# A change to a kernel

A Trainium2 kernel in raw Bass. Each change is traced through the code before it is run; then its result is given, and at the end why.

## The inputs

From the reference program:

~~~python
kernel_name = 'mk_decoder_preln_d1_seqx_r8_5eba38'
~~~

The reference program's inputs, by name, type and shape:

~~~text
x: float32 [2, 256, 512]
ctx_4096: float32 [2, 512, 512]
L0_attn_norm_w: float32 [512]
L0_attn_in_proj_w: float32 [18560, 512]
L0_attn_conv_w: float32 [10240, 4]
L0_attn_conv_b: float32 [10240]
L0_attn_dt_bias: float32 [128]
L0_attn_A_log: float32 [128]
L0_attn_Dp: float32 [128]
L0_attn_gnorm_w: float32 [8192]
L0_attn_out_proj_w: float32 [512, 8192]
L0_xattn_x1_scale: float32 [1]
L0_xattn_x1_zp: float32 [1]
L0_xattn_x2_scale: float32 [1]
L0_xattn_x2_zp: float32 [1]
L0_ffn_W: float32 [512, 512]
L0_ffn_b: float32 [512]
L0_ffn_A: float32 [512, 32]
L0_ffn_Bmat: float32 [32, 512]
L0_ffn_LiMEs: float32 [8, 32]
~~~

## The kernel

This version passes the check below. Parts that the changes do not touch are left out, as marked.

~~~python
import concourse.bass as bass
from concourse import mybir
from contextlib import ExitStack
D = 512
B, S = 2, 256
T = B * S
P = 128
TT = T // P
KT = D // P
HEADS, HD, GROUPS = 128, 64, 8
INNER = HEADS * HD
PAIRS = INNER // P
PPG = PAIRS // GROUPS
TAPS = 4
W_IN = 2 * KT * P
W_ALL = W_IN + D
N_PAR = 8
W_ROW = W_ALL + N_PAR
BC_W = 2 * KT * P
BC_ROW = BC_W + 2 * (TAPS + 1)
CTX = 512
EXPERTS, RANK = 8, 32
GATE = RANK + EXPERTS
MJ = S + P
EPS, EPS_RMS, EPS_G = 1e-5, 1e-5, 1e-5
CENTRE = 128.0
ROUND = 1.5 * 2.0 ** 23
OUT_SCALE = 16.0 / RANK
WARM_UP = 40
# ... lines 30 to 32 left out
def build(nc, x_d, ctx_d, wdt_d, dtpar_d, normw_d, wmain_d, wbc_d, quant_d, wffn_d, ffnb_d,
          gate_d, bmat_d, limes_d, limest_d, out_d):
    f32, f32r, bf16 = mybir.dt.float32, mybir.dt.float32r, mybir.dt.bfloat16
    ALU, ACT, AX = mybir.AluOpType, mybir.ActivationFunctionType, mybir.AxisListType
    ds = bass.ds
    with ExitStack() as ctx:
        def sb(name, shape, dt=f32):
            return ctx.enter_context(nc.sbuf_tensor(name, shape, dt))
        def sem(name):
            return ctx.enter_context(nc.semaphore(name))
        cs_dram = nc.dram_tensor("cs_rows", [HEADS, T], f32).ap()
        acc = sb("acc", [P, TT, D])
# ... lines 45 to 51 left out
        wout_hi = sb("wout_hi", [P, 4, D], f32r)
        wout_lo = sb("wout_lo", [P, 4, D], f32r)
        bc_raw = sb("bc_raw", [P, BC_ROW])
# ... lines 55 to 61 left out
        conv_bc = sb("conv_bc", [P, T])
# ... lines 63 to 68 left out
        y_hi = sb("y_hi", [P, 2, T], f32r)
        y_lo = sb("y_lo", [P, 2, T], f32r)
        sq = sb("sq", [P, 2, T])
        sqacc = sb("sqacc", [P, T])
        ms = sb("ms", [P, TT])
        rstd = sb("rstd", [P, TT])
        ident = sb("ident", [P, P])
        causal = sb("causal", [P, MJ])
        ones = sb("ones", [P, 1])
        onesb = sb("onesb", [P, P], bf16)
        half_neg = sb("half_neg", [P, TT])
        dtpar = sb("dtpar", [P, 2])
        negA = sb("negA", [P, 1])
        normw = sb("normw", [P, KT])
        stats = sb("stats", [P, TT, 6])
# ... lines 84 to 90 stand in the diff
        wffn_hi = sb("wffn_hi", [P, 2 * D], f32r)
        wffn_lo = sb("wffn_lo", [P, 2 * D], f32r)
        gate_raw = sb("gate_raw", [P, KT, GATE])
        gate_hi = sb("gate_hi", [P, KT, GATE], f32r)
# ... lines 95 to 105 stand in the diff
        rows = csx[:].rearrange("p r b h m -> p (r b h m)").rearrange("p (n t) -> p n t", t=T)
        wdt = rows[:, 0, :]
        residual = (yg[:, 0, :], yg[:, 1, :], sq[:, 0, :], sq[:, 1, :])
        wdt_hi, wdt_lo = y_hi[:, 0, :], y_lo[:, 0, :]
        dtT, csT = rows[:, 3, :], rows[:, 4, :]
        tmpA, tmpB, tmpC, onesT = rows[:, 1, :], rows[:, 2, :], rows[:, 5, :], v[:]
        qscaled, ctxsum = rows[:, 0:TT, :], rows[:, TT:TT + B, :]
        qT = hidT[:].rearrange("p r t -> p (r t)").bitcast(bf16).rearrange("p (t d) -> p t d", t=TT)
        qround = gate[:].rearrange("p r t -> p (r t)").bitcast(bf16).rearrange("p (t d) -> p t d", t=TT)
        identb = sb("identb", [P, P], bf16)
# ... lines 116 to 122 stand in the diff
        def ctxq(n):
            return ctx_raw[:, n - 1, :].bitcast(bf16)[:, 0:D] if n else ctx_first[:]
        def wffn(k, lower):
            if k < 2:
                return (wbc_lo if lower else wbc_hi)[:, k * D:(k + 1) * D]
            return (wffn_lo if lower else wffn_hi)[:, (k - 2) * D:(k - 1) * D]
        ps_out = ctx.enter_context(nc.psum_tensor("ps_out", [P, TT, D], f32))
        ps_h = ctx.enter_context(nc.psum_tensor("ps_h", [P, T], f32))
        ps_z = ctx.enter_context(nc.psum_tensor("ps_z", [P, T], f32))
        ps_y = ctx.enter_context(nc.psum_tensor("ps_y", [P, T], f32))
        ps_t = ctx.enter_context(nc.psum_tensor("ps_t", [P, T], f32))
        work = (ps_h, ps_z, ps_y, ps_t)
        x_in = [sem(f"x_in{t}") for t in range(TT)]
        wdt_in, pre_in, qpar_in, ctx_in = sem("wdt_in"), sem("pre_in"), sem("qpar_in"), sem("ctx_in")
        cs_out = sem("cs_out")
        w_in = [sem(f"w_in{i}") for i in range(4)]
        csx_in = [sem(f"csx_in{i}") for i in range(2)]
        bc_in, ffn_in, bmat_in, stored = sem("bc_in"), sem("ffn_in"), sem("bmat_in"), sem("stored")
        pre_dve, pre_act, pre_pool, pre_pe = sem("pre_dve"), sem("pre_act"), sem("pre_pool"), sem("pre_pe")
        pe_hid, pe_gate, pe_bc, pe_cb = sem("pe_hid"), sem("pe_gate"), sem("pe_bc"), sem("pe_cb")
        pe_tr, pe_y, pe_out, pe_ss = sem("pe_tr"), sem("pe_y"), sem("pe_out"), sem("pe_ss")
        act_tap, act_hid, act_gate = sem("act_tap"), sem("act_hid"), sem("act_gate")
        act_tapbc, act_bc, act_exp = sem("act_tapbc"), sem("act_bc"), sem("act_exp")
        act_yhi, act_sq = sem("act_yhi"), sem("act_sq")
        dve_conv, dve_convbc, dve_hiddt = sem("dve_conv"), sem("dve_convbc"), sem("dve_hiddt")
        low_win, low_wout, low_wbc, dve_cb = sem("low_win"), sem("low_wout"), sem("low_wbc"), sem("dve_cb")
        dve_m, dve_v, dve_yg, dve_ylo = sem("dve_m"), sem("dve_v"), sem("dve_yg"), sem("dve_ylo")
        dve_ms, dve_acc = sem("dve_ms"), sem("dve_acc")
        pool_win, pool_wout, pool_wbc = sem("pool_win"), sem("pool_wout"), sem("pool_wbc")
# ... lines 152 to 165 stand in the diff
                slot(eng, k, 0, k, True, False)
            with eng.Fori(1, GROUPS - 1) as g:
                for k in range(PPG):
                    slot(eng, PPG * g + k, g, k, False, False)
            for k in range(PPG):
                slot(eng, PPG * (GROUPS - 1) + k, GROUPS - 1, k, False, True)
        block = ctx.enter_context(nc.Block())
        @block.sync
        def _(eng):
            for t in range(TT):
                eng.dma_start(acc[:, t, :], x_d[t // 2, (t % 2) * P:(t % 2 + 1) * P, :]).then_inc(x_in[t], 16)
# ... lines 177 to 179 left out
            eng.dma_start(bc_raw[:], wbc_d[0]).then_inc(bc_in, 16)
# ... lines 181 to 222 left out
        def _(eng):
# ... lines 224 to 283 left out
            def slot(eng, s, g, k, first, last):
# ... lines 285 to 306 left out
                if k == 4:
                    eng.tensor_scalar(wbc_hi[:], bc_raw[:, 0:BC_W], 1.0, 0.0, ALU.mult, ALU.add).then_inc(pool_wbc, 1)
                    lower_bc(g + 2)
                sum_squares(s, g, k, first)
                if k == 1 and not first:
                    eng.wait_ge(dve_ms, g)
                    eng.tensor_tensor(rstd[:], ms[:], half_neg[:], ALU.pow).then_inc(pool_rstd, 1)
            def sum_squares(s, g, k, first):
                if k == 1 or (first and k == 0):
                    return
                eng.wait_ge(act_sq, s)
                if k == 2:
                    if late(g):
                        eng.wait_ge(pe_ss, g)
                    eng.tensor_tensor(sqacc[:], sq[:, 0, :], sq[:, 1, :], ALU.add).then_inc(pool_sq, 1)
                else:
# ... lines 323 to 363 stand in the diff
            eng.activation(wdt_hi, wdt, ACT.Copy).then_inc(pre_act, 1)
            eng.wait_ge(pre_in, 32)
            for k in range(KT):
                eng.wait_ge(pre_pe, k + 1)
                eng.activation(hT_hi[:, k, :], ps_out[:, k, :], ACT.Identity, scale=normw[:, k:k + 1]).then_inc(pre_act, 1)
            eng.wait_ge(pre_dve, DVE_ABS)
            eng.activation(tmpA, tmpA, ACT.Exp, scale=-1.0).then_inc(pre_act, 1)
            eng.activation(negA[:], dtpar[:, 1:2], ACT.Exp).then_inc(pre_act, 1)
            def tap_bc(which, g, bank, out):
                base = BC_W + which * (TAPS + 1)
# ... lines 374 to 376 left out
                eng.activation(out, bank[:], ACT.Identity, bias=bc_raw[:, base + TAPS:base + TAPS + 1],
                               scale=bc_raw[:, base + TAPS - 1:base + TAPS]).then_inc(act_tapbc, 1)
# ... lines 379 to 383 left out
            def tap(s, g, k):
# ... lines 385 to 389 left out
                eng.activation(conv[:], ps_h[:], ACT.Identity, bias=w_raw[:, r4, W_ALL + 4:W_ALL + 5],
                               scale=w_raw[:, r4, W_ALL + 3:W_ALL + 4]).then_inc(act_tap, 1)
# ... lines 392 to 426 left out
            def decays(s, k):
# ... lines 428 to 432 left out
                for b in range(B):
                    for h in range(2):
                        for t, lo, n in ((2 * b, 0, S), (2 * b + 1, S, P)):
                            done = eng.activation(decay[:, r2, b, h, lo:lo + n], csx[:, r2, b, h, lo:lo + n],
                                                  ACT.Exp, bias=cs_own[:, r2, t, h:h + 1])
                done.then_inc(act_exp, 1)
            def hidden(s, k):
                eng.wait_ge(dve_conv, 3 * s + 3)
# ... lines 441 to 443 left out
            def gates(s, k):
                eng.wait_ge(pe_gate, s + 1)
                if late(s - 1):
                    eng.wait_ge(dve_yg, s - 1)
                eng.activation(gate[:, k % 2, :], ps_z[:], ACT.Silu).then_inc(act_gate, 1)
# ... lines 449 to 455 stand in the diff
                q2, q4 = (k - 1) % 2, (k - 1) % 4
                eng.wait_ge(dve_yg, s)
                if late(s - 2):
                    eng.wait_ge(pe_out, s - 2)
                eng.activation(y_hi[:, q2, :], yg[:, q2, :], ACT.Copy,
                               scale=w_raw[:, q4, W_ALL + 6:W_ALL + 7]).then_inc(act_yhi, 1)
                if not (first and k < 3):
                    gs, ks = (g, k - 3) if k >= 3 else (g - 1, k - 3 + PPG)
# ... lines 464 to 532 stand in the diff
        @block.vector
        def _(eng):
            n_pre = [0]
            def pre(ins):
                n_pre[0] += 1
                ins.then_inc(pre_dve, 1)
            for t in range(TT):
                eng.wait_ge(x_in[t], 16)
                pre(eng.bn_stats(stats[:, t, :], acc[:, t, :]))
# ... lines 542 to 604 left out
            def slot(eng, s, g, k, first, last):
# ... lines 606 to 634 left out
                eng.tensor_tensor(decay[:, r2], decay[:, r2], cbm[:].unsqueeze(2).broadcast_to([P, B, 2, MJ]),
                                  ALU.mult).then_inc(dve_m, 1)
# ... lines 637 to 644 left out
            def conv_hidden(s, k):
                eng.wait_ge(act_tap, s + 1)
                convolve(conv[:], ps_h[:], w_raw[:, k % 4, W_ALL:W_ALL + TAPS], dve_conv, 3 * s)
            def constants():
                eng.wait_ge(qpar_in, 16)
                for n in range(2):
                    eng.reciprocal(qinv[:, n:n + 1], qpar[:, 2 * n:2 * n + 1]).then_inc(dve_half, 1)
# ... lines 652 to 660 stand in the diff
                eng.tensor_scalar(x, x, 0.0, 255.0, ALU.max, ALU.min).then_inc(dve_ctx, 1)
                eng.wait_ge(dve_ctx, 2 * k + 1)
                eng.tensor_scalar(ctxq(k), x, ROUND, -(ROUND + CENTRE), ALU.add, ALU.add).then_inc(dve_ctx, 1)
            def scale_hidden(s, k):
# ... lines 665 to 668 left out
                own = dt_tok[:, :, ds(2 * (s - 1), 2)].unsqueeze(3).broadcast_to([P, TT, 2, HD])
                eng.tensor_tensor(hid_dt[:, q2].rearrange("p t (h c) -> p t h c", h=2),
                                  ps_t[:].rearrange("p (t h c) -> p t h c", t=TT, h=2), own,
                                  ALU.mult).then_inc(dve_hiddt, 1)
# ... lines 673 to 685 left out
            def lower_y(s, k):
                q2, q4 = (k - 1) % 2, (k - 1) % 4
                eng.wait_ge(act_yhi, s)
                eng.scalar_tensor_tensor(out=y_lo[:, q2, :], in0=yg[:, q2, :],
                                         scalar=w_raw[:, q4, W_ALL + 6:W_ALL + 7],
                                         in1=y_hi[:, q2, :].bitcast(f32), op0=ALU.mult,
                                         op1=ALU.subtract).then_inc(dve_ylo, 1)
            def mean_squares(g):
                eng.wait_ge(pe_ss, g + 1)
                eng.tensor_scalar(ms[:], ps_t[:, 0:TT], 1.0 / (INNER // GROUPS), EPS_G, ALU.mult,
                                  ALU.add).then_inc(dve_ms, 1)
            def add_group(g):
                eng.wait_ge(pool_rstd, g + 1)
                eng.wait_ge(pe_out, PPG * (g + 1))
                for t in range(TT):
                    add_tile(t)
            def add_tile(t):
                eng.scalar_tensor_tensor(out=acc[:, t, :], in0=ps_out[:, t, :], scalar=rstd[:, t:t + 1],
                                         in1=acc[:, t, :], op0=ALU.mult, op1=ALU.add).then_inc(dve_acc, 1)
            slots(eng, slot)
# ... lines 706 to 776 stand in the diff
                n_mix[0] += 1
                ins.then_inc(mix_dve, 1)
# ... lines 779 to 823 stand in the diff
            eng.wait_ge(mix_act, 2)
            mix(eng.tensor_scalar(sg, sg, 1.0, None, ALU.add))
            settle()
            mix(eng.reciprocal(sg, sg))
# ... lines 828 to 842 stand in the diff
            eng.wait_ge(mix_act, 4)
            mix(eng.tensor_tensor(zst[2 * RANK:3 * RANK, :], zp, zst[0:RANK, :].bitcast(f32), ALU.subtract))
# ... lines 845 to 851 stand in the diff
            def tr(out, src, n=P):
                return nc.tensor.transpose(out, src, ident[:n, :n])
            def keep_up(bank, n):
                for _ in range(n):
                    mm(bank[:, 0:P], identb[:], identb[:], start=True, stop=True)
            eng.wait_ge(pre_pool, 9)
            keep_up(ps_t, WARM_UP)
# ... lines 859 to 892 left out
            def slot(eng, s, g, k, first, last):
# ... lines 894 to 929 left out
                for t in range(TT):
                    done = tr(ps_t[:, t * P:(t + 1) * P], hidT[:, r2, t * P:(t + 1) * P])
# ... lines 932 to 938 left out
            def scan_heads(s, k):
# ... lines 940 to 944 left out
                for b in range(B):
                    for src, lo, n in ((2 * b, 0, S), (2 * b + 1, S, P)):
                        for h in range(2):
                            done = mm(ps_y[h * HD:(h + 1) * HD, (b + 1) * S - n:(b + 1) * S],
# ... lines 949 to 951 left out
            def project_out(s, g, k):
                pair, q2, q4 = (k - 2) % PPG, (k - 2) % 2, (k - 2) % 4
                eng.wait_ge(dve_ylo, s - 1)
                for t in range(TT):
                    if k == 2 and late(TT * g):
                        eng.wait_ge(dve_acc, TT * (g - 1) + t + 1)
                    for n, (y, w) in enumerate(((y_hi, wout_hi), (y_hi, wout_lo), (y_lo, wout_hi))):
                        done = mm(ps_out[:, t, :], y[:, q2, t * P:(t + 1) * P], w[:, q4, :],
                                  start=pair == 0 and n == 0, stop=pair == PPG - 1 and n == 2)
                done.then_inc(pe_out, 1)
            def sum_channels(g):
                eng.wait_ge(pool_sq, (PPG - 1) * (g + 1))
                for t in range(TT):
                    done = mm(ps_t[:, t:t + 1], sqacc[:, t * P:(t + 1) * P], ones[:], start=True, stop=True)
                done.then_inc(pe_ss, 1)
            slots(eng, slot)
# ... lines 968 to 986 stand in the diff
                done.then_inc(c_mm, 1)
            def products(out, lower, upper, t, passes=(0, 1, 2)):
                for n in passes:
                    x, part = ((xT_hi, upper), (xT_hi, lower), (xT_lo, upper))[n]
                    for k in range(KT):
                        mm(out, x[:, t, k * P:(k + 1) * P], part(k), start=n == 0 and k == 0,
                           stop=n == 2 and k == KT - 1)
            def turn_rounded(t):
                eng.wait_ge(q_round, t + 1)
                eng.wait_ge(dve_acc, TT * (GROUPS - 1) + t + 1)
                bank = ps_out[:, t, :].bitcast(bf16)
                for k in range(KT):
# ... lines 999 to 1012 stand in the diff
            def gate_columns(t):
                eng.wait_ge(n_lo, t + 1)
                eng.wait_ge(gate_low, 1)
                n = 0
                for w, x in ((gate_hi, xT_hi), (gate_hi, xT_lo), (gate_lo, xT_hi)):
                    for k in range(KT):
                        done = mm(ps_out[0:GATE, t, 0:P], w[:, k, :], x[:, t, k * P:(k + 1) * P], start=n == 0,
                                  stop=n == 3 * KT - 1)
                        n += 1
# ... lines 1022 to 1070 stand in the diff
            eng.wait_ge(bst_done, 2)
            for t in range(TT):
                mm(work[t][:], zst[:, t * P:(t + 1) * P], bst, start=False, stop=True,
                   skip_group_check=True).then_inc(d_mm, 1)
DVE_VAR = 2 * TT + 2
DVE_H = DVE_VAR + 1 + TT
DVE_HT = DVE_H + KT
DVE_R = DVE_HT + TT + 1
DVE_V = DVE_R + 1
DVE_ABS = DVE_V + 1
DVE_ONEP = DVE_ABS + 1
DVE_CS = DVE_ONEP + 4 + B
# ... lines 1083 to 1091 stand in the diff
    import numpy as np
    a = {k: np.asarray(x) for k, x in i.items()}
    def by_width(w):
        return w.T.reshape(KT, P, -1).transpose(1, 0, 2)
    win, conv_w, conv_b = a["L0_attn_in_proj_w"], a["L0_attn_conv_w"], a["L0_attn_conv_b"]
    gates, hidden = win[:INNER], win[INNER:2 * INNER]
    gn = GROUPS * P
    rows_b, rows_c = win[2 * INNER:2 * INNER + gn], win[2 * INNER + gn:2 * INNER + 2 * gn]
    rows_dt = win[2 * INNER + 2 * gn:]
    wout = a["L0_attn_out_proj_w"].T
# ... lines 1102 to 1149 left out
~~~

## The check

Each version is built for the chip and then run in the instruction-level simulator with its race detector on. The run must end, and the outputs must be finite and agree with the reference within bounds. A version can fail by a data race, a semaphore race, a deadlock, NaN or inf, wrong values, a read of memory that it has not written, or a refusal by the build. The simulator fills memory that was never written with NaN and refuses most reads of bytes that still belong to an earlier tile.

## Change 1, to the kernel above

~~~diff
--- before.py
+++ after.py
@@ -84,7 +84,9 @@
         mv = sb("mv", [P, TT, 2])
         qpar = sb("qpar", [P, 4])
         qinv = sb("qinv", [P, 2])
-        qcon = sb("qcon", [P, 4])
+        qcon = sb("qcon", [P, 6])
+        unround = sb("unround", [P, 1])
+        onesf = sb("onesf", [2, P])
         rowsum = sb("rowsum", [P, TT])
         ctx_raw = sb("ctx_raw", [P, B * CTX // P, D])
         ctx_first = sb("ctx_first", [P, D], bf16)
@@ -95,11 +97,11 @@
         gate_lo = sb("gate_lo", [P, KT, GATE], f32r)
         lnv = sb("lnv", [P, 2, TT])
         lnr = sb("lnr", [P, 2, TT])
+        shiftq = sb("shiftq", [P, TT])
         biasb = sb("biasb", [P, D])
-        odd = sb("odd", [P, 1])
         limes = sb("limes", [EXPERTS, RANK])
         limesT = sb("limesT", [RANK, EXPERTS])
-        ffn_small = sb("ffn_small", [P, 9, TT, EXPERTS])
+        ffn_small = sb("ffn_small", [P, 9, B, EXPERTS])
         ffn_one = sb("ffn_one", [P, 8, TT])
         normed = decay[:].rearrange("p r b h m -> p (r b h m)")[:, 0:TT * D].rearrange("p (t d) -> p t d", t=TT)
         hnorm = w_raw[:, 2:4].rearrange("p r w -> p (r w)")[:, 0:TT * D].rearrange("p (t d) -> p t d", t=TT)
@@ -116,7 +118,7 @@
         xT_hi, xT_lo = wout_hi, wout_lo
         zh = v[0:GATE, :]
         zp = conv[0:RANK, :]
-        wT = conv_bc[0:EXPERTS, :]
+        wT = conv_bc[0:EXPERTS, 0:T // 2]
         bmat = sqacc[0:RANK, :]
         zst = y_hi[0:3 * RANK, 0, :]
         bst = y_lo[0:3 * RANK, 0, :]
@@ -152,14 +154,15 @@
         pool_own, pool_sel = sem("pool_own"), sem("pool_sel")
         pool_sq, pool_rstd = sem("pool_sq"), sem("pool_rstd")
         act_ctx, dve_ctx, dve_half = sem("act_ctx"), sem("dve_ctx"), sem("dve_half")
-        c_mm, c_sum, r_sum, r_add = sem("c_mm"), sem("c_sum"), sem("r_sum"), sem("r_add")
+        c_mm, c_sum, r_sum, out_tile = sem("c_mm"), sem("c_sum"), sem("r_sum"), sem("out_tile")
         bst_done, bstlo_done, gate_split, gate_low = sem("bst_done"), sem("bstlo_done"), sem("gate_split"), sem("gate_low")
+        ffn_split, ffn_low = sem("ffn_split"), sem("ffn_low")
         ln_step, ln_var, ln_root, ln_out = sem("ln_step"), sem("ln_var"), sem("ln_root"), sem("ln_out")
-        q_scaled, q_step, q_round = sem("q_scaled"), sem("q_step"), sem("q_round")
-        q_tr, q_copy, x_shift = sem("q_tr"), sem("q_copy"), sem("x_shift")
+        q_shift, q_scaled, q_whole, q_round = sem("q_shift"), sem("q_scaled"), sem("q_whole"), sem("q_round")
+        q_tr, q_copy = sem("q_tr"), sem("q_copy")
         x_mm, x_add, n_tr, n_hi, n_lo = sem("x_mm"), sem("x_add"), sem("n_tr"), sem("n_hi"), sem("n_lo")
         g_mm, g_copy, bias_add = sem("g_mm"), sem("g_copy"), sem("bias_add")
-        mix_dve, mix_act, mix_pool, mix_pe = sem("mix_dve"), sem("mix_act"), sem("mix_pool"), sem("mix_pe")
+        mix_dve, mix_act, mix_pe = sem("mix_dve"), sem("mix_act"), sem("mix_pe")
         d_mm, y_done, h_turned = sem("d_mm"), sem("y_done"), sem("h_turned")
         def slots(eng, slot):
             for k in range(PPG):
@@ -323,41 +326,22 @@
                     eng.wait_ge(pool_sq, (PPG - 1) * g + k - 2 if k else (PPG - 1) * (g - 1) + PPG - 2)
                     eng.tensor_tensor(sqacc[:], sqacc[:], sq[:, (k - 1) % 2, :], ALU.add).then_inc(pool_sq, 1)
             slots(eng, slot)
-            eng.wait_ge(bc_in, 16 * (GROUPS + 2))
-            eng.tensor_scalar(wffn_hi[:], bc_raw[:, 0:BC_W], 1.0, 0.0, ALU.mult, ALU.add).then_inc(pool_wbc, 1)
             eng.wait_ge(dve_ms, GROUPS)
-            eng.tensor_tensor(rstd[:], ms[:], half_neg[:], ALU.pow).then_inc(pool_rstd, 1)
+            eng.tensor_tensor(rstd[:, 0:1], ms[:, 0:1], half_neg[:, 0:1], ALU.pow).then_inc(pool_rstd, 1)
+            eng.tensor_tensor(rstd[:, 1:TT], ms[:, 1:TT], half_neg[:, 1:TT], ALU.pow).then_inc(pool_rstd, 1)
             def root(r, t):
                 eng.wait_ge(ln_var, TT * r + t + 1)
                 eng.tensor_tensor(lnr[:, r, t:t + 1], lnv[:, r, t:t + 1], half_neg[:, 0:1],
                                   ALU.pow).then_inc(ln_root, 1)
-            def shift(t):
-                eng.wait_ge(c_sum, 2)
-                eng.wait_ge(r_add, t + 1)
-                eng.tensor_tensor(qscaled[:, t, :], qscaled[:, t, :], ctxsum[:, t // 2, :], ALU.add).then_inc(x_shift, 1)
             def add_bias(t):
                 eng.wait_ge(ffn_in, 64)
-                eng.wait_ge(ln_out, TT + t + 1)
+                eng.wait_ge(ln_out, t + 1)
                 eng.tensor_tensor(acc[:, t, :], acc[:, t, :], biasb[:], ALU.add).then_inc(bias_add, 1)
-            for t in range(TT):
-                root(0, t)
-            eng.wait_ge(pool_wbc, GROUPS + 2)
-            eng.tensor_tensor(wffn_lo[:], bc_raw[:, 0:BC_W], wffn_hi[:].bitcast(f32), ALU.subtract).then_inc(low_wbc, 1)
-            eng.wait_ge(gate_split, 1)
-            eng.tensor_tensor(gate_lo[:], gate_raw[:], gate_hi[:].bitcast(f32), ALU.subtract).then_inc(gate_low, 1)
-            shift(0)
-            shift(1)
-            root(1, 0)
-            shift(2)
-            root(1, 1)
-            shift(3)
-            root(1, 2)
-            root(1, 3)
+            for r in range(2):
+                for t in range(TT):
+                    root(r, t)
             for t in range(TT):
                 add_bias(t)
-            eng.wait_ge(mix_dve, MIX_ABS)
-            eng.partition_all_reduce(ffn_one[:, 1, 0:2], ffn_one[:, 0, 0:2], P,
-                                     bass.bass_isa.ReduceOp.max).then_inc(mix_pool, 1)
         @block.scalar
         def _(eng):
             eng.wait_ge(wdt_in, 16)
@@ -449,7 +433,7 @@
             def scale_context(k):
                 if k == 0:
                     eng.wait_ge(ctx_in, 16)
-                    eng.wait_ge(dve_half, 6)
+                    eng.wait_ge(dve_half, 10)
                 eng.activation(ctx_raw[:, k, :], ctx_raw[:, k, :], ACT.Identity, bias=qpar[:, 3:4],
                                scale=qinv[:, 1:2]).then_inc(act_ctx, 1)
             def finish_y(s, g, k, first):
@@ -464,69 +448,76 @@
                     eng.wait_ge(pool_sq, (PPG - 1) * gs + max(ks, 1))
                 eng.activation(sq[:, q2, :], yg[:, q2, :], ACT.Square).then_inc(act_sq, 1)
             slots(eng, slot)
-            finish_y(PAIRS, GROUPS, 0, False)
+            eng.wait_ge(bc_in, 16 * (GROUPS + 2))
+            eng.activation(wffn_hi[:], bc_raw[:, 0:BC_W], ACT.Copy).then_inc(ffn_split, 1)
             eng.wait_ge(ffn_in, 64)
             eng.activation(gate_hi[:], gate_raw[:], ACT.Copy).then_inc(gate_split, 1)
+            finish_y(PAIRS, GROUPS, 0, False)
             def column_sums(b):
                 eng.wait_ge(c_mm, b + 1)
                 eng.wait_ge(act_exp, PAIRS)
-                eng.activation(ctxsum[:, b, :], work[2 + b][:], ACT.Identity, bias=qcon[:, 3:4],
-                               scale=qcon[:, 0:1]).then_inc(c_sum, 1)
-            def shifted(t):
-                eng.wait_ge(x_mm, t + 1)
-                eng.activation(rowsum[:, t:t + 1], ps_out[:, t, D // 2:D // 2 + 1], ACT.Copy,
-                               scale=qcon[:, 1:2]).then_inc(r_sum, 1)
-                eng.wait_ge(r_sum, t + 1)
-                eng.wait_ge(q_round, t + 1)
-                eng.activation(qscaled[:, t, :], work[t][:], ACT.Identity, bias=rowsum[:, t:t + 1]).then_inc(r_add, 1)
+                eng.activation(ctxsum[0:1, b, :], work[2 + b][0:1, :], ACT.Identity, bias=qcon[0:1, 3:4],
+                               scale=qcon[0:1, 0:1]).then_inc(c_sum, 1)
             def scaled(t):
-                eng.wait_ge(ln_out, t + 1)
+                eng.wait_ge(q_shift, t + 1)
                 eng.wait_ge(act_exp, PAIRS)
-                eng.activation(qscaled[:, t, :], normed[:, t, :], ACT.Identity, bias=qpar[:, 1:2],
-                               scale=qinv[:, 0:1]).then_inc(q_scaled, 1)
+                eng.activation(qscaled[:, t, :], acc[:, t, :], ACT.Relu, bias=shiftq[:, t:t + 1],
+                               scale=lnr[:, 0, t:t + 1]).then_inc(q_scaled, 1)
+            def centred(t):
+                eng.wait_ge(q_whole, t + 1)
+                eng.wait_ge(dve_yg, PAIRS)
+                eng.activation(qround[:, t, :], qscaled[:, t, :], ACT.Identity, bias=unround[:]).then_inc(q_round, 1)
             def q_turned(t):
                 eng.wait_ge(q_tr, t + 1)
                 eng.wait_ge(dve_v, PAIRS)
                 eng.activation(qT[:, t, :], ps_out[:, t, :].bitcast(bf16)[:, 0:D], ACT.Copy).then_inc(q_copy, 1)
+            def row_sums(t):
+                eng.wait_ge(x_mm, t + 1)
+                eng.activation(rowsum[:, t:t + 1], ps_out[:, t, D // 2:D // 2 + 1], ACT.Copy,
+                               scale=qcon[:, 5:6]).then_inc(r_sum, 1)
             def n_upper(t):
                 eng.wait_ge(n_tr, t + 1)
                 eng.activation(xT_hi[:, t, :], ps_out[:, t, :], ACT.Copy).then_inc(n_hi, 1)
+            def gate_copy(t):
+                eng.wait_ge(g_mm, t + 1)
+                eng.activation(zh[:, t * P:(t + 1) * P], ps_out[0:GATE, t, 0:P], ACT.Copy).then_inc(g_copy, 1)
             column_sums(0)
             column_sums(1)
             scaled(0)
             scaled(1)
+            centred(0)
             q_turned(0)
             scaled(2)
+            centred(1)
             q_turned(1)
-            shifted(0)
+            row_sums(0)
             scaled(3)
+            centred(2)
             q_turned(2)
-            shifted(1)
+            row_sums(1)
+            centred(3)
             q_turned(3)
-            shifted(2)
-            shifted(3)
+            row_sums(2)
             n_upper(0)
+            row_sums(3)
             n_upper(1)
-            eng.wait_ge(bmat_in, 16)
-            eng.wait_ge(dve_ylo, PAIRS)
-            eng.wait_ge(pe_out, PAIRS)
-            eng.activation(bst[0:RANK, :], bmat, ACT.Copy).then_inc(bst_done, 1)
-            eng.activation(bst[2 * RANK:3 * RANK, :], bmat, ACT.Copy).then_inc(bst_done, 1)
-            def gate_copy(t):
-                eng.wait_ge(g_mm, t + 1)
-                eng.activation(zh[:, t * P:(t + 1) * P], ps_out[0:GATE, t, 0:P], ACT.Copy).then_inc(g_copy, 1)
             gate_copy(0)
             n_upper(2)
             gate_copy(1)
             n_upper(3)
             gate_copy(2)
             gate_copy(3)
+            eng.wait_ge(bmat_in, 16)
+            eng.wait_ge(dve_ylo, PAIRS)
+            eng.wait_ge(out_tile, TT)
+            eng.activation(bst[0:RANK, :], bmat, ACT.Copy).then_inc(bst_done, 1)
+            eng.activation(bst[2 * RANK:3 * RANK, :], bmat, ACT.Copy).then_inc(bst_done, 1)
             eng.wait_ge(mix_dve, MIX_LOGITS)
             eng.activation(ffn_small[:, 3], ffn_small[:, 2], ACT.Exp).then_inc(mix_act, 1)
             eng.wait_ge(mix_dve, MIX_THRESH)
             eng.activation(ffn_small[:, 6], ffn_small[:, 5], ACT.Exp, scale=-2.0).then_inc(mix_act, 1)
-            eng.wait_ge(mix_pe, 2)
-            eng.activation(wT, ps_out[0:EXPERTS, 1, :], ACT.Copy).then_inc(mix_act, 1)
+            eng.wait_ge(mix_pe, 4)
+            eng.activation(wT, ps_out[0:EXPERTS, 1, 0:T // 2], ACT.Copy).then_inc(mix_act, 1)
             eng.wait_ge(mix_dve, MIX_ZP)
             eng.activation(zst[0:RANK, :], zp, ACT.Copy).then_inc(mix_act, 1)
             eng.activation(zst[RANK:2 * RANK, :], zp, ACT.Copy).then_inc(mix_act, 1)
@@ -652,9 +643,13 @@
                     eng.tensor_scalar(qcon[:, n:n + 1], qpar[:, 2 * n + 1:2 * n + 2], -1.0, CENTRE, ALU.mult,
                                       ALU.add).then_inc(dve_half, 1)
                 eng.tensor_tensor(qcon[:, 2:3], qpar[:, 0:1], qpar[:, 2:3], ALU.mult).then_inc(dve_half, 1)
-                eng.wait_ge(dve_half, 5)
+                eng.tensor_tensor(qcon[:, 4:5], qpar[:, 0:1], qpar[:, 0:1], ALU.mult).then_inc(dve_half, 1)
+                eng.memset(unround[:], -(ROUND + CENTRE)).then_inc(dve_half, 1)
+                eng.memset(onesf[:], 1.0).then_inc(dve_half, 1)
+                eng.wait_ge(dve_half, 8)
                 eng.tensor_scalar(qcon[:, 3:4], qcon[:, 0:1], qcon[:, 1:2], float(CTX), ALU.mult,
                                   ALU.mult).then_inc(dve_half, 1)
+                eng.tensor_tensor(qcon[:, 5:6], qcon[:, 1:2], qcon[:, 2:3], ALU.mult).then_inc(dve_half, 1)
             def quantise_context(k):
                 x = ctx_raw[:, k, :]
                 eng.wait_ge(act_ctx, k + 1)
@@ -706,71 +701,79 @@
             scale_hidden(PAIRS, 0)
             combine(PAIRS, 0)
             lower_y(PAIRS, 0)
+            eng.wait_ge(ffn_split, 1)
+            eng.tensor_tensor(wffn_lo[:], bc_raw[:, 0:BC_W], wffn_hi[:].bitcast(f32), ALU.subtract).then_inc(ffn_low, 1)
             eng.wait_ge(pe_ss, GROUPS)
-            eng.tensor_reduce(ms[:], ps_t[:, 0:2 * TT].rearrange("p (n t) -> p t n", t=TT), AX.X, ALU.add).then_inc(dve_half, 1)
-            eng.wait_ge(dve_half, 7)
-            eng.tensor_scalar(ms[:], ms[:], 1.0 / (INNER // GROUPS), EPS_G, ALU.mult, ALU.add).then_inc(dve_ms, 1)
-            eng.tensor_reduce(odd[:], ident[:].rearrange("p (n two) -> p n two", two=2)[:, :, 1], AX.X,
-                              ALU.add).then_inc(dve_half, 1)
-            eng.wait_ge(pool_rstd, GROUPS)
-            eng.wait_ge(pe_out, PAIRS)
-            def variance(r, t):
+            eng.tensor_scalar(ms[:], ps_h[:, 0:TT], 1.0 / (INNER // GROUPS), EPS_G, ALU.mult, ALU.add).then_inc(dve_ms, 1)
+            eng.wait_ge(gate_split, 1)
+            eng.tensor_tensor(gate_lo[:], gate_raw[:], gate_hi[:].bitcast(f32), ALU.subtract).then_inc(gate_low, 1)
+            def last_group(t):
+                eng.wait_ge(out_tile, t + 1)
+                eng.wait_ge(pool_rstd, GROUPS + min(t, 1))
+                add_tile(t)
+                eng.wait_ge(dve_acc, TT * (GROUPS - 1) + t + 1)
+            def moments(r, t):
                 eng.bn_stats(stats[:, t, :], acc[:, t, :]).then_inc(ln_step, 1)
+            def spread(r, t):
                 eng.wait_ge(ln_step, 2 * (TT * r + t) + 1)
                 eng.bn_aggr(mv[:, t, :], stats[:, t, :]).then_inc(ln_step, 1)
                 eng.wait_ge(ln_step, 2 * (TT * r + t) + 2)
-                eng.tensor_scalar(lnv[:, r, t:t + 1], mv[:, t, 1:2], EPS, None, ALU.add).then_inc(ln_var, 1)
-            def norm(r, t):
-                eng.wait_ge(ln_root, TT * r + t + 1)
-                if r:
-                    eng.wait_ge(q_scaled, t + 1)
-                eng.tensor_scalar(normed[:, t, :], acc[:, t, :], mv[:, t, 0:1], lnr[:, r, t:t + 1],
-                                  ALU.subtract, ALU.mult).then_inc(ln_out, 1)
-            def last_group(t):
-                add_tile(t)
-                eng.wait_ge(dve_acc, TT * (GROUPS - 1) + t + 1)
-                variance(0, t)
-            def quantise(t):
+                eng.tensor_scalar(lnv[:, r, t:t + 1], mv[:, t, 1:2], EPS, None if r else qcon[:, 4:5], ALU.add,
+                                  *(() if r else (ALU.mult,))).then_inc(ln_var, 1)
+            def offset(t):
+                eng.wait_ge(ln_root, t + 1)
+                eng.scalar_tensor_tensor(out=shiftq[:, t:t + 1], in0=mv[:, t, 0:1], scalar=lnr[:, 0, t:t + 1],
+                                         in1=qpar[:, 1:2], op0=ALU.mult, op1=ALU.subtract,
+                                         reverse1=True).then_inc(q_shift, 1)
+            def whole(t):
                 eng.wait_ge(q_scaled, t + 1)
-                eng.tensor_scalar(qscaled[:, t, :], qscaled[:, t, :], 0.0, 255.0, ALU.max, ALU.min).then_inc(q_step, 1)
-                eng.wait_ge(q_step, t + 1)
-                eng.tensor_scalar(qround[:, t, :], qscaled[:, t, :], ROUND, -(ROUND + CENTRE), ALU.add,
-                                  ALU.add).then_inc(q_round, 1)
+                eng.tensor_scalar(qscaled[:, t, :], qscaled[:, t, :], 255.0, ROUND, ALU.min, ALU.add).then_inc(q_whole, 1)
             def cross(t):
-                eng.wait_ge(x_shift, t + 1)
-                eng.scalar_tensor_tensor(out=acc[:, t, :], in0=qscaled[:, t, :], scalar=qcon[:, 2:3],
+                eng.wait_ge(x_mm, t + 1)
+                eng.scalar_tensor_tensor(out=acc[:, t, :], in0=work[t][:], scalar=qcon[:, 2:3],
                                          in1=acc[:, t, :], op0=ALU.mult, op1=ALU.add).then_inc(x_add, 1)
                 eng.wait_ge(x_add, t + 1)
-                variance(1, t)
+                moments(1, t)
+                spread(1, t)
+            def norm(t):
+                eng.wait_ge(ln_root, TT + t + 1)
+                eng.tensor_scalar(normed[:, t, :], acc[:, t, :], mv[:, t, 0:1], lnr[:, 1, t:t + 1],
+                                  ALU.subtract, ALU.mult).then_inc(ln_out, 1)
             def n_lower(t):
                 eng.wait_ge(n_hi, t + 1)
                 eng.tensor_tensor(xT_lo[:, t, :], ps_out[:, t, :], xT_hi[:, t, :].bitcast(f32),
                                   ALU.subtract).then_inc(n_lo, 1)
             last_group(0)
+            moments(0, 0)
+            spread(0, 0)
             last_group(1)
-            norm(0, 0)
+            moments(0, 1)
+            offset(0)
+            spread(0, 1)
             last_group(2)
-            norm(0, 1)
-            quantise(0)
+            moments(0, 2)
+            offset(1)
+            spread(0, 2)
+            whole(0)
             last_group(3)
-            norm(0, 2)
-            quantise(1)
-            norm(0, 3)
-            quantise(2)
-            quantise(3)
+            moments(0, 3)
+            offset(2)
+            spread(0, 3)
+            whole(1)
+            offset(3)
+            whole(2)
             cross(0)
+            whole(3)
             cross(1)
-            norm(1, 0)
+            norm(0)
             cross(2)
-            norm(1, 1)
+            norm(1)
             n_lower(0)
             cross(3)
-            norm(1, 2)
+            norm(2)
             n_lower(1)
-            norm(1, 3)
+            norm(3)
             n_lower(2)
-            eng.wait_ge(bst_done, 1)
-            eng.tensor_tensor(bst[RANK:2 * RANK, :], bmat, bst[0:RANK, :].bitcast(f32), ALU.subtract).then_inc(bstlo_done, 1)
             n_lower(3)
             n_mix = [0]
             def mix(ins):
@@ -779,45 +782,41 @@
             def settle():
                 eng.wait_ge(mix_dve, n_mix[0])
             hs, dl, lg, ex, pr, df, sg, wt, ab = (ffn_small[:, i] for i in range(9))
-            wide = [P, TT, EXPERTS]
+            wide = [P, B, EXPERTS]
+            turned_h = ps_out[:, 2, 0:B * EXPERTS].rearrange("p (t e) -> p t e", t=B)
+            turned_d = ps_out[:, 3, 0:B * EXPERTS].rearrange("p (t e) -> p t e", t=B)
+            eng.wait_ge(h_turned, 1)
+            mix(eng.tensor_tensor(hs, turned_h, biasb[:, 0:EXPERTS].unsqueeze(1).broadcast_to(wide), ALU.add))
             eng.wait_ge(mix_pe, 1)
-            eng.wait_ge(h_turned, 1)
-            mix(eng.tensor_tensor(hs, ps_out[:, 2, 0:TT * EXPERTS].rearrange("p (t e) -> p t e", t=TT),
-                                  biasb[:, 0:EXPERTS].unsqueeze(1).broadcast_to(wide), ALU.add))
-            mix(eng.tensor_copy(dl, ps_out[:, 3, 0:TT * EXPERTS].rearrange("p (t e) -> p t e", t=TT)))
-            settle()
-            for n, src in enumerate((hs, dl)):
-                mix(eng.scalar_tensor_tensor(out=(ab, wt)[n], in0=src, scalar=-1.0, in1=src, op0=ALU.mult, op1=ALU.max))
-            settle()
-            for n in range(2):
-                mix(eng.tensor_reduce(ffn_one[:, 2, n:n + 1], (ab, wt)[n], AX.XY, ALU.max))
-            settle()
-            eng.wait_ge(dve_half, 8)
-            mix(eng.tensor_scalar(ffn_one[:, 0, 0:2], ffn_one[:, 2, 0:2], odd[:], None, ALU.mult))
+            mix(eng.tensor_reduce(ffn_one[:, 0, 1:2], turned_d, AX.XY, ALU.max, apply_absolute_value=True))
+            settle()
+            mix(eng.tensor_reduce(ffn_one[:, 0, 0:1], hs, AX.XY, ALU.max, apply_absolute_value=True))
             assert n_mix[0] == MIX_ABS
-            eng.wait_ge(mix_pool, 1)
-            mix(eng.tensor_scalar(ffn_one[:, 3, 0:2], ffn_one[:, 1, 0:2], 1e-6, None, ALU.max))
-            settle()
-            mix(eng.reciprocal(ffn_one[:, 4, 0:2], ffn_one[:, 3, 0:2]))
-            settle()
-            mix(eng.tensor_scalar(hs, hs, ffn_one[:, 4, 0:1], 0.5, ALU.mult, ALU.mult))
-            mix(eng.tensor_scalar(dl, dl, ffn_one[:, 4, 1:2], 0.5, ALU.mult, ALU.mult))
-            settle()
-            mix(eng.tensor_tensor(hs, hs, dl, ALU.add))
-            settle()
-            mix(eng.tensor_reduce(ffn_one[:, 5, :], hs, AX.X, ALU.max))
-            settle()
-            mix(eng.tensor_tensor(lg, hs, ffn_one[:, 5, :].unsqueeze(2).broadcast_to(wide), ALU.subtract))
+            eng.wait_ge(mix_pe, 2)
+            mix(eng.tensor_reduce(ffn_one[0:2, 1, 0:1], ps_out[0:2, 2, D // 2:D // 2 + P], AX.X, ALU.max))
+            settle()
+            mix(eng.tensor_scalar(ffn_one[0:2, 2, 0:1], ffn_one[0:2, 1, 0:1], 1e-6, 2.0, ALU.max, ALU.mult))
+            settle()
+            mix(eng.reciprocal(ffn_one[0:2, 3, 0:1], ffn_one[0:2, 2, 0:1]))
+            settle()
+            mix(eng.tensor_scalar(ffn_one[0:2, 4, 0:2], ident[0:2, 0:2], ffn_one[0:2, 3, 0:1], None, ALU.mult))
+            assert n_mix[0] == MIX_SCALES
+            eng.wait_ge(mix_pe, 3)
+            mix(eng.tensor_copy(ffn_one[:, 5, 0:2], ps_out[:, 3, D // 2:D // 2 + 2]))
+            settle()
+            mix(eng.tensor_scalar(dl, turned_d, ffn_one[:, 5, 1:2], None, ALU.mult))
+            settle()
+            mix(eng.scalar_tensor_tensor(out=lg, in0=hs, scalar=ffn_one[:, 5, 0:1], in1=dl, op0=ALU.mult, op1=ALU.add))
             assert n_mix[0] == MIX_LOGITS
             eng.wait_ge(mix_act, 1)
-            mix(eng.tensor_reduce(ffn_one[:, 6, :], ex, AX.X, ALU.add))
-            settle()
-            mix(eng.reciprocal(ffn_one[:, 7, :], ffn_one[:, 6, :]))
-            settle()
-            mix(eng.tensor_tensor(pr, ex, ffn_one[:, 7, :].unsqueeze(2).broadcast_to(wide), ALU.mult))
-            settle()
-            for t in range(TT):
-                mix(eng.max(ab[:, t, :], pr[:, t, :]))
+            mix(eng.tensor_reduce(ffn_one[:, 6, 0:B], ex, AX.X, ALU.add))
+            settle()
+            mix(eng.reciprocal(ffn_one[:, 7, 0:B], ffn_one[:, 6, 0:B]))
+            settle()
+            mix(eng.tensor_tensor(pr, ex, ffn_one[:, 7, 0:B].unsqueeze(2).broadcast_to(wide), ALU.mult))
+            settle()
+            for b in range(B):
+                mix(eng.max(ab[:, b, :], pr[:, b, :]))
             settle()
             mix(eng.tensor_tensor(df, pr, ab[:, :, 1:2].broadcast_to(wide), ALU.subtract))
             assert n_mix[0] == MIX_THRESH
@@ -828,15 +827,17 @@
             settle()
             mix(eng.tensor_tensor(wt, pr, sg, ALU.mult))
             settle()
-            mix(eng.tensor_reduce(ffn_one[:, 5, :], wt, AX.X, ALU.add))
-            settle()
-            mix(eng.tensor_scalar(ffn_one[:, 5, :], ffn_one[:, 5, :], 1e-9, None, ALU.add))
-            settle()
-            mix(eng.reciprocal(ffn_one[:, 6, :], ffn_one[:, 5, :]))
-            settle()
-            mix(eng.tensor_tensor(wt, wt, ffn_one[:, 6, :].unsqueeze(2).broadcast_to(wide), ALU.mult))
+            mix(eng.tensor_reduce(ffn_one[:, 6, 0:B], wt, AX.X, ALU.add))
+            settle()
+            mix(eng.tensor_scalar(ffn_one[:, 7, 0:B], ffn_one[:, 6, 0:B], 1e-9, None, ALU.add))
+            settle()
+            mix(eng.reciprocal(ffn_one[:, 6, 0:B], ffn_one[:, 7, 0:B]))
+            settle()
+            mix(eng.tensor_tensor(wt, wt, ffn_one[:, 6, 0:B].unsqueeze(2).broadcast_to(wide), ALU.mult))
             assert n_mix[0] == MIX_WT
-            eng.wait_ge(mix_pe, 3)
+            eng.wait_ge(bst_done, 1)
+            eng.tensor_tensor(bst[RANK:2 * RANK, :], bmat, bst[0:RANK, :].bitcast(f32), ALU.subtract).then_inc(bstlo_done, 1)
+            eng.wait_ge(mix_pe, 5)
             mix(eng.scalar_tensor_tensor(out=zp, in0=zh[0:RANK, :], scalar=OUT_SCALE, in1=ps_out[0:RANK, 0, :],
                                          op0=ALU.mult, op1=ALU.mult))
             assert n_mix[0] == MIX_ZP
@@ -845,7 +846,9 @@
             for t in range(TT):
                 eng.wait_ge(d_mm, t + 1)
                 eng.wait_ge(bias_add, t + 1)
-                eng.tensor_tensor(acc[:, t, :], acc[:, t, :], work[t][:], ALU.add).then_inc(y_done, 1)
+                eng.wait_ge(r_sum, t + 1)
+                eng.scalar_tensor_tensor(out=acc[:, t, :], in0=acc[:, t, :], scalar=rowsum[:, t:t + 1], in1=work[t][:],
+                                         op0=ALU.add, op1=ALU.add).then_inc(y_done, 1)
         @block.tensor
         def _(eng):
             mm = nc.tensor.matmul
@@ -968,19 +971,25 @@
             scan_heads(PAIRS, 0)
             project_out(PAIRS, GROUPS, 0)
             eng.wait_ge(pool_sq, (PPG - 1) * GROUPS - 1)
-            eng.wait_ge(dve_hiddt, PAIRS)
-            for t in range(TT):
-                mm(ps_t[:, t:t + 1], sqacc[:, t * P:(t + 1) * P], ones[:], start=True, stop=True)
+            eng.wait_ge(dve_conv, 3 * PAIRS)
+            for t in range(TT):
+                mm(ps_h[:, t:t + 1], sqacc[:, t * P:(t + 1) * P], ones[:], start=True, stop=False, skip_group_check=True)
+            eng.wait_ge(act_sq, PAIRS)
+            for t in range(TT):
+                done = mm(ps_h[:, t:t + 1], sq[:, (PAIRS - 1) % 2, t * P:(t + 1) * P], ones[:], start=False, stop=True,
+                          skip_group_check=True)
+            done.then_inc(pe_ss, 1)
             eng.wait_ge(low_wout, PAIRS)
-            project_out(PAIRS + 1, GROUPS, 1)
-            eng.wait_ge(act_sq, PAIRS)
-            for t in range(TT):
-                done = mm(ps_t[:, TT + t:TT + t + 1], sq[:, (PAIRS - 1) % 2, t * P:(t + 1) * P], ones[:],
-                          start=True, stop=True)
-            done.then_inc(pe_ss, 1)
+            eng.wait_ge(dve_ylo, PAIRS)
+            last2, last4 = (PAIRS - 1) % 2, (PAIRS - 1) % 4
+            for t in range(TT):
+                mm(ps_out[:, t, :], y_hi[:, last2, t * P:(t + 1) * P], wout_hi[:, last4, :], start=False, stop=False)
+                mm(ps_out[:, t, :], y_hi[:, last2, t * P:(t + 1) * P], wout_lo[:, last4, :], start=False, stop=False)
+                mm(ps_out[:, t, :], y_lo[:, last2, t * P:(t + 1) * P], wout_hi[:, last4, :], start=False,
+                   stop=True).then_inc(out_tile, 1)
             eng.wait_ge(dve_ctx, 2 * PPG)
             eng.wait_ge(dve_v, PAIRS)
-            eng.wait_ge(dve_ms, GROUPS)
+            eng.wait_ge(dve_hiddt, PAIRS)
             for b in range(B):
                 for k in range(KT):
                     done = mm(work[2 + b][:], onesb[:], ctxq(b * KT + k), start=k == 0, stop=k == KT - 1)
@@ -999,14 +1008,16 @@
                     done = nc.tensor.transpose(bank[:, k * P:(k + 1) * P], qround[:, t, k * P:(k + 1) * P], identb[:])
                 done.then_inc(q_tr, 1)
             def cross(t):
+                mm(work[t][:], onesf[0:1, :], ctxsum[0:1, t // 2, :], start=True, stop=False)
                 eng.wait_ge(q_copy, t + 1)
                 for k in range(KT):
                     turned = qT[:, t, k * P:(k + 1) * P]
-                    mm(work[t][:], turned, ctxq(t // 2 * KT + k), start=k == 0, stop=k == KT - 1)
+                    mm(work[t][:], turned, ctxq(t // 2 * KT + k), start=False, stop=k == KT - 1)
                     done = mm(ps_out[:, t, D // 2:D // 2 + 1], turned, onesb[:, 0:1], start=k == 0, stop=k == KT - 1)
                 done.then_inc(x_mm, 1)
             def turn_normed(t):
-                eng.wait_ge(ln_out, TT + t + 1)
+                eng.wait_ge(ln_out, t + 1)
+                eng.wait_ge(r_sum, t + 1)
                 for k in range(KT):
                     done = tr(ps_out[:, t, k * P:(k + 1) * P], normed[:, t, k * P:(k + 1) * P])
                 done.then_inc(n_tr, 1)
@@ -1022,49 +1033,57 @@
                 done.then_inc(g_mm, 1)
             def ffn(t, passes=(0, 1, 2)):
                 eng.wait_ge(x_add, t + 1)
-                eng.wait_ge(low_wbc, GROUPS + 2)
+                eng.wait_ge(ffn_low, 1)
+                eng.wait_ge(low_wbc, GROUPS + 1)
                 products(work[t][:], lambda k: wffn(k, True), lambda k: wffn(k, False), t, passes)
-            keep_up(work[0], 2 * WARM_UP)
+            spare = work[3]
+            eng.wait_ge(c_sum, 2)
+            keep_up(spare, WARM_UP // 2)
             for t in range(TT):
                 turn_rounded(t)
-                if t >= 2:
-                    eng.wait_ge(c_sum, t - 1)
-                keep_up(work[t], WARM_UP // 5)
+                keep_up(spare, WARM_UP // 5)
                 cross(t)
-            eng.wait_ge(r_add, 1)
-            keep_up(work[0], WARM_UP // 3)
+                if t < TT - 1:
+                    keep_up(spare, WARM_UP // 5)
             turn_normed(0)
-            keep_up(work[0], WARM_UP // 3)
+            keep_up(ps_out[:, 3, :], WARM_UP // 3)
             turn_normed(1)
             gate_columns(0)
             ffn(0, (0,))
             turn_normed(2)
             gate_columns(1)
+            ffn(0, (1,))
             turn_normed(3)
             gate_columns(2)
-            ffn(0, (1,))
+            ffn(0, (2,))
             gate_columns(3)
             eng.wait_ge(g_copy, TT)
-            for t in range(TT):
-                done = nc.tensor.transpose(ps_out[:, 2, t * EXPERTS:(t + 1) * EXPERTS], zh[RANK:GATE, t * P:(t + 1) * P],
+            anchors = zh[:].rearrange("r (b a two) -> r b a two", b=B, two=2)[:, :, :, 1]
+            for b in range(B):
+                done = nc.tensor.transpose(ps_out[:, 2, b * EXPERTS:(b + 1) * EXPERTS], anchors[RANK:GATE, b, :],
                                            ident[RANK:GATE, RANK:GATE])
             done.then_inc(h_turned, 1)
-            for t in range(TT):
-                done = mm(ps_out[:, 3, t * EXPERTS:(t + 1) * EXPERTS], zh[0:RANK, t * P:(t + 1) * P], limesT[:],
+            for b in range(B):
+                done = mm(ps_out[:, 3, b * EXPERTS:(b + 1) * EXPERTS], anchors[0:RANK, b, :], limesT[:],
                           start=True, stop=True)
             done.then_inc(mix_pe, 1)
-            ffn(0, (2,))
-            ffn(1)
-            ffn(2)
-            ffn(3, (0,))
+            ffn(1, (0,))
+            eng.wait_ge(mix_dve, MIX_ABS)
+            tr(ps_out[0:2, 2, D // 2:D // 2 + P], ffn_one[:, 0, 0:2]).then_inc(mix_pe, 1)
+            ffn(1, (1,))
+            eng.wait_ge(mix_dve, MIX_SCALES)
+            mm(ps_out[:, 3, D // 2:D // 2 + 2], onesf[:], ffn_one[0:2, 4, 0:2], start=True, stop=True).then_inc(mix_pe, 1)
+            ffn(1, (2,))
+            ffn(2, (0, 1))
             eng.wait_ge(mix_dve, MIX_WT)
-            for t in range(TT):
-                done = tr(ps_out[0:EXPERTS, 1, t * P:(t + 1) * P], ffn_small[:, 7, t, :])
+            for b in range(B):
+                done = tr(ps_out[0:EXPERTS, 1, b * P:(b + 1) * P], ffn_small[:, 7, b, :])
             done.then_inc(mix_pe, 1)
+            ffn(2, (2,))
             eng.wait_ge(mix_act, 3)
-            anchors = wT.rearrange("e (a two) -> e a two", two=2)[:, :, 1:2].broadcast_to([EXPERTS, T // 2, 2])
-            mm(ps_out[0:RANK, 0, :], limes[:], anchors, start=True, stop=True).then_inc(mix_pe, 1)
-            ffn(3, (1, 2))
+            mm(ps_out[0:RANK, 0, :], limes[:], wT.unsqueeze(2).broadcast_to([EXPERTS, T // 2, 2]), start=True,
+               stop=True).then_inc(mix_pe, 1)
+            ffn(3)
             eng.wait_ge(mix_dve, MIX_ZP + 1)
             eng.wait_ge(mix_act, 5)
             eng.wait_ge(bstlo_done, 1)
@@ -1083,9 +1102,10 @@
 PE_DT = KT + 1
 PE_TOK = PE_DT + 2
 ACT_TOK = KT + 6
-MIX_ABS = 7
-MIX_LOGITS = MIX_ABS + 7
-MIX_THRESH = MIX_LOGITS + 3 + TT + 1
+MIX_ABS = 3
+MIX_SCALES = MIX_ABS + 4
+MIX_LOGITS = MIX_SCALES + 3
+MIX_THRESH = MIX_LOGITS + 3 + B + 1
 MIX_WT = MIX_THRESH + 7
 MIX_ZP = MIX_WT + 1
 def lay_out(i):
~~~

### Trace

1. The diff, in order.
- Buffers: `qcon` grows to 6 columns. `unround`, `onesf` [2,P] and `shiftq` are new, `odd` goes, and `ffn_small` and `wT` are halved.
- Semaphores: `out_tile`, `ffn_split`, `ffn_low`, `q_shift` and `q_whole` replace `r_add`, `x_shift`, `q_step` and `mix_pool`.
- Pool: the last `rstd` is split in two; the `wffn`, `gate_lo`, `shift` and all-reduce work leaves.
- Scalar: takes `wffn_hi`, one-row `column_sums`, `scaled`, `centred` and `row_sums`.
- Vector: more constants, `ms` from `ps_h`, `offset`, `whole`, `cross`, and a new mixing sequence.
- Tensor: the last square sums go to `ps_h`, the last projection is split by tile, `cross` is seeded, `keep_up` goes to other banks, and the mixing matmuls change.
- Constants: `MIX_*`.

2. Constants. `dve_half` counts 2 reciprocals, 2 `tensor_scalar`, `qcon[2]`, `qcon[4]` and two memsets, which is 8. `wait_ge(dve_half, 8)` guards `qcon[3]` and `qcon[5]`, giving 10, and Scalar waits for 10. `unround` and `onesf` are therefore written before Scalar's context work, and PE reaches `onesf` only after `c_sum` 2, which follows it. Closed.

3. Mixing counts. `hs` and two reductions give 3 = `MIX_ABS`. Reduce, scale, reciprocal and diagonal give 7 = `MIX_SCALES`. Copy, `dl` and `lg` give 10 = `MIX_LOGITS`. Sum, reciprocal, `pr`, two `max` and `df` give 16 = `MIX_THRESH`. The seven up to `wt` give 23 = `MIX_WT`, and `zp` gives 24. `mix_pe` goes limes 1, transpose 2, broadcast 3, `wT` source 4, last 5, matching the waits 1, 2, 3, 4 and 5. Closed.

4. `rstd`. `pool_rstd` reaches 7 in slots for g = 1..7. The two split writes give 8 and 9. `last_group(0)` waits for 8 and reads column 0; t ≥ 1 waits for 9. `out_tile` t+1 orders PE's writes of bank t. Closed.

5. Quantisation algebra. `lnv` = (var+EPS)·s², so the -0.5 power gives 1/(s·sd). `shiftq` is qpar[1] − mean·lnr by `reverse1`. Relu, minimum with 255, add ROUND, then Scalar adds −(ROUND+CENTRE): the same integers. `rowsum` is a per-token constant, which leaves the second normalisation unchanged and is added in the last loop. Values agree.

6. `cross` on PE. `work[t]` starts with `onesf[0:1]` times `ctxsum[0:1]`, then accumulates with `start=False`. `ctxsum` is complete by `c_sum` 2. The column `ps_out[:, t, 256]` lies in another bank, so neither start touches the other's bits. Only one group is open per bank. Closed.

7. The square sums on `ps_h`. The bank is free: `wait_ge(dve_conv, 3 * PAIRS)` covers the last convolution. Now the starts:
`mm(ps_h[:, t:t + 1], sqacc[...], ones[:], start=True, stop=False, skip_group_check=True)` for t = 0, 1, 2, 3, followed by
`mm(ps_h[:, t:t + 1], sq[...], ones[:], start=False, stop=True, ...)` for t = 0..3.
`ps_h` is [P, 512] fp32, one 2 KiB bank, so all four columns are in one bank and all 128 partitions are written each time.
Question: do the first partial sums survive to be added to?
By the Trainium skill's page on PSUM, a matmul with `first_mm` clears the written bits of the whole bank over the quadrants it writes, not only of its columns, and leaves the data.
- t=0: column 0 set.
- t=1: all cleared, column 1 set.
- t=2: all cleared, column 2 set.
- t=3: all cleared, column 3 set.
Second loop, no start: column 0 has a clear bit, so it is overwritten by the last pair's sum and its bit is set. Columns 1 and 2 likewise. Column 3 has its bit and adds.
So columns 0..2 hold one pair's squares and column 3 holds all eight (PPG = 64/8). `skip_group_check` silences the group check; it does not alter the bits. The removed code used eight separate columns, each a closed group, and added them with `tensor_reduce`, so it did not depend on the bits.

8. Following it. `eng.tensor_scalar(ms[:], ps_h[:, 0:TT], 1.0 / (INNER // GROUPS), EPS_G, ...)` gives about 1/8 of the true mean square for tiles 0..2. `rstd` is then about 2.8 times too large, and `add_tile(t)` adds the last group's projection into `acc` for 384 of 512 tokens with that factor. `acc` is the residual that goes to the output, and nothing divides the factor out. The values stay finite.

9. `keep_up(ps_out[:, 3, :], WARM_UP // 3)` after `turn_normed(0)`. It writes columns 0..127 of bank 3, 13 times. Earlier reads there: `q_turned(3)` is ordered by `q_copy` 4 inside `cross(3)`. But `row_sums(3)` reads column 256 of the same bank on Scalar, queued after `n_upper(0)`, which waits `n_tr` 1. PE waits only `r_sum` 1 here. The bytes are disjoint, yet nothing orders the two on the bank, and the skill's PSUM page says different addresses of one bank and quadrant still collide. This is a possible bank conflict, depending on whether the two overlap in time: one 512-column copy on Scalar stands before the read, and thirteen short matmuls run on PE meanwhile.

10. Remaining places. `turn_normed(t)` waits `r_sum` t+1, which protects its own bank. The transpose into `ps_out[0:2, 2, 256:384]` waits `MIX_ABS`, and the broadcast into bank 3 waits `MIX_SCALES`, after Vector's earlier reads. `bst` overwrites `y_lo` only after `out_tile` TT. `wffn_lo` and `gate_lo` are gated by `ffn_low` and `gate_low`. No cycle appears: Vector's `whole(0)` needs `offset(0)`, already issued, and Scalar's `centred(0)` needs `whole(0)`. `cross(0)` on Vector comes after `whole(2)`, which needs `scaled(2)`, reached after `q_turned(0)`, for which PE needs only `q_round` 1. The last operation has one PSUM tensor input.

11. Weighing. The cleared bits of step 7 arise on every schedule and spoil three of the four tiles. The bank conflict of step 9 is possible and turns on timing. The forecast is wrong, finite values, with a bank conflict as the second choice.

Verdict before the run: it gives wrong values (chance of passing: 17 in 100).

### Result

The version failed with a data race.

~~~text
PsumBankConflict: PSUM bank conflict (core 0): Activation READ(ps_out) and the earlier PE WRITE(ps_out) both use PSUM bank 3, partitions 0-31, and nothing orders them: the earlier instruction is PE instruction #3561 and engine Activation is only synchronized with PE instructions through #3548.
Prior Instruction I-4652 :  PE Matmult out=[dt.float32@ps_out_set+1536:[[2048, 128], [1, 128]]] in=[dt.bfloat16@identb_set:[[128, 128], [1, 128]], dt.bfloat16@identb_set:[[128, 128], [1, 128]]] start_tensor_calc=True stop_tensor_calc=True tile_size=(128, 128) tile_position=(0, 0) 
Current Instruction I-1813 : ACT Activation wait:S[x_mm]>=4 out=[dt.float32@rowsum_set+3:[[4, 128], [1, 1]]] in=[dt.float32@ps_out_set+1792:[[2048, 128], [1, 1]], 0, dt.float32@qcon_set+5:[[6, 128], [1, 1]], 0] func=ActivationFunctionType.Copy  update:S[r_sum]++1
~~~

## Trying a fix

Step 9 found it: PE #3561 is a `keep_up` write to bank 3, the Activation read is `row_sums(3)`, ordered only through PE #3548 by `x_mm` 4. Bank 1 after `r_sum` 2 is free. Step 7's cleared bits need each column's two matmuls adjacent.

~~~diff
--- before.py
+++ after.py
@@ -973,8 +973,7 @@
             eng.wait_ge(pool_sq, (PPG - 1) * GROUPS - 1)
             eng.wait_ge(dve_conv, 3 * PAIRS)
+            eng.wait_ge(act_sq, PAIRS)
             for t in range(TT):
                 mm(ps_h[:, t:t + 1], sqacc[:, t * P:(t + 1) * P], ones[:], start=True, stop=False, skip_group_check=True)
-            eng.wait_ge(act_sq, PAIRS)
-            for t in range(TT):
                 done = mm(ps_h[:, t:t + 1], sq[:, (PAIRS - 1) % 2, t * P:(t + 1) * P], ones[:], start=False, stop=True,
                           skip_group_check=True)
@@ -1047,5 +1046,6 @@
                     keep_up(spare, WARM_UP // 5)
             turn_normed(0)
-            keep_up(ps_out[:, 3, :], WARM_UP // 3)
+            eng.wait_ge(r_sum, 2)
+            keep_up(ps_out[:, 1, :], WARM_UP // 3)
             turn_normed(1)
             gate_columns(0)
~~~

Bank 1's last readers, `q_turned(1)` and `row_sums(1)`, precede `r_sum` 2, which `turn_normed(1)` awaits anyway. Each `ps_h` column now finishes before the next start clears the bits. `act_sq` moves ahead of four matmuls that Scalar does not await, so no cycle is added. A later race in the mixing or a value bound, hidden by the early stop, remains the main risk. Chance of passing: 85 in 100.

The patched version passed the check.

The passing run confirms the two edits together; neither was tested alone, nor on a chip. The patch cures the conflict; it also issues the `sqacc` sums only after the wait for `act_sq`, and the filler only after `r_sum` 2. "ordered only through PE #3548 by `x_mm` 4" is false: #3548 is `turn_normed(0)`'s last transpose, reached by `n_tr` 1. "need each column's two matmuls adjacent" is false too: by the written-bit rule, starting only at t=0 would also keep the sums.

## Why change 1 failed

The deciding rule is in the message (one bank and partitions, nothing ordering them) and in the Trainium skill's PSUM page, which guards by bank × quadrant, not address.

Before the change, this filler went to `work[0]` after `r_add` 1, away from the `ps_out` banks. `turn_normed(3)`'s write to bank 3 came after `ln_out` 8, which followed Scalar's `shifted(3)` through `r_add` and `x_shift`.

A chip is exposed too: by that page, overlapping accesses raise `PSUM_COLLISION` and mostly spoil the read; whether these overlap was not run.

The trace in hindsight. Step 9 found the exact pair but closed it as "a possible bank conflict, depending on whether the two overlap in time", and step 11 ranked it below step 7. That applied the chip's condition to a check whose race detector asks for order. Step 9 had itself written that nothing orders the two on the bank. Its "PE waits only `r_sum` 1 here" leaves out the `ln_out` 1 wait in `turn_normed(0)`, but that comes from Vector's `norm(0)`, which needs no Scalar work as late as `row_sums(3)`. The missing edge is fixed by the code, not by the number of columns copied. Step 10's "PE needs only `q_round` 1" likewise leaves out `dve_acc` 29, which Vector's `add_tile(0)` reaches before `whole(0)`, so its finding of no cycle stands.

Step 11 also ignored when each fault is met: a conflict stops the run at the read, while wrong values show only when outputs are compared.

Step 7's arithmetic follows the written-bit rule that it cites, and no run contradicts it. The failing run stopped without comparing outputs, and the patched version had both places mended, so its effect on the values was not run.

To carry over. When matmuls, filler or not, move to another PSUM bank, list every other engine's access to that bank in the quadrants they write, disjoint columns included, and find the semaphore or chain of semaphores that orders each one. A missing edge counts as a failure under the race detector whatever the timing, ahead of faults seen only in the outputs.
